# A change to a kernel

A Trainium2 kernel in Tile for eight cores. Each change is traced through the code before it is run; then its result is given, and at the end why.

## The inputs

The reference program's inputs, by name, type and shape, before any split over the cores:

~~~text
x: bfloat16 [32, 512, 512]
adj: bfloat16 [32, 512, 512]
L0_gnn_Wq: bfloat16 [512, 512]
L0_gnn_bq: bfloat16 [512]
L0_gnn_Wk: bfloat16 [512, 512]
L0_gnn_bk: bfloat16 [512]
L0_gnn_Wv: bfloat16 [512, 512]
L0_gnn_bv: bfloat16 [512]
L0_gnn_Wo: bfloat16 [512, 512]
L0_gnn_bo: bfloat16 [512]
L0_gnn_gamma: bfloat16 [512]
L0_gnn_beta: bfloat16 [512]
L1_gnn_fc_w: bfloat16 [512, 512]
L1_gnn_fc_b: bfloat16 [512]
L1_gnn_q_w: bfloat16 [1, 512]
L1_gnn_q_b: bfloat16 [1]
L1_gnn_k_w: bfloat16 [1, 512]
L1_gnn_k_b: bfloat16 [1]
~~~

## The kernel

This version passes the check below.

~~~python
import concourse.bass as bass
import concourse.tile as tile
from concourse import mybir
from concourse.libnrt import PhysicalAddress, get_dma_mask_from_physical
from concourse.masks import make_identity
from concourse.replica_groups import logical_to_physical_core_id
F32 = mybir.dt.float32
BF = mybir.dt.bfloat16
AF = mybir.ActivationFunctionType
ALU = mybir.AluOpType
PSUM = bass.MemoryType.PSUM
NB, N, D, H, DK = 4, 512, 512, 8, 64
LN_EPS, ADJ_MIN, NEG, SLOPE = 1e-5, 1e-8, 1e9, 0.01
CORE = ("core_a", "core_b", "hbm")
def input_shard_spec():
    return {"x": (CORE, None, None), "adj": (CORE, None, None)}
def kernel(tc, ins, outs):
    nc = tc.nc
    out = outs[0]
    recv = [nc.dram_tensor(f"recv{i}", [8, 128, D], BF) for i in range(4 * NB)]
    with (
        tc.sbuf_pool(name="const", bufs=1) as cp,
        tc.sbuf_pool(name="wnat", bufs=5) as wnp,
        tc.sbuf_pool(name="io", bufs=2) as iop,
        tc.sbuf_pool(name="l0", bufs=2) as l0,
        tc.sbuf_pool(name="l1", bufs=1) as l1,
        tc.sbuf_pool(name="ep", bufs=2) as ep,
        tc.sbuf_pool(name="mm", bufs=2) as mmp,
        tc.sbuf_pool(name="small", bufs=2) as sp,
        tc.tile_pool(name="psqk", bufs=2, space=PSUM) as psqk,
        tc.tile_pool(name="pspv", bufs=1, space=PSUM) as pspv,
        tc.tile_pool(name="psmp", bufs=2, space=PSUM) as psmp,
        tc.tile_pool(name="psmj", bufs=1, space=PSUM) as psmj,
        tc.collective(replica_groups=[list(range(8))], shared_outs=[r[:, :, :] for r in recv], sems=4 * NB) as cc,
    ):
        nc.scalar.preload_act_table_set("natural_log_exp_and_others")
        pid = nc.sync.partition_id()
        warm = cp.tile([128, 512], BF, name="warm")
        nc.vector.memset(warm[:], 0.0)
        wps = psqk.tile([128, 2, 512], F32, name="qk")
        for _ in range(12):
            nc.tensor.matmul(wps[:, 0, :], warm[:, 0:128], warm[:], start=True, stop=True)
        ident = cp.tile([128, 128], BF, name="ident")
        make_identity(nc, ident[:])
        def load_x(b):
            xs = iop.tile([128, 4, D], BF, name="xs")
            nc.sync.dma_start(out=xs[:], in_=ins["x"][b].rearrange("(t p) d -> p t d", p=128))
            return xs
        def load_a(b):
            aj = iop.tile([128, 4, N], BF, name="aj")
            nc.sync.dma_start(out=aj[:], in_=ins["adj"][b].rearrange("(t p) d -> p t d", p=128))
            return aj
        def load_w(name):
            w = wnp.tile([128, 4, D], BF, name="wnat")
            nc.sync.dma_start(out=w[:], in_=ins[name][:, :].rearrange("(t p) d -> p t d", p=128))
            return w
        def col_bias(src, name):
            t = cp.tile([128, 4], BF, name="cb_" + name)
            nc.sync.dma_start(out=t[:], in_=src.rearrange("(t p) -> p t", p=128))
            return t
        def row_bc(src, name):
            t = cp.tile([128, src.shape[0]], BF, name="rb_" + name)
            nc.sync.dma_start(out=t[:], in_=src.unsqueeze(0).broadcast_to([128, src.shape[0]]))
            return t
        def tr_chunk(pool, src, dst, j2, post=None):
            ps = pool.tile([128, 2, 512], BF, name="ps")
            for jj in range(2):
                for i in range(4):
                    j = 2 * j2 + jj
                    nc.tensor.transpose(ps[:, jj, i * 128:(i + 1) * 128], src[:, i, j * 128:(j + 1) * 128], ident[:])
            o = dst[:, 2 * j2:2 * j2 + 2, :]
            if post is None:
                nc.vector.tensor_copy(o, ps[:])
            else:
                post(o, ps[:], 2 * j2)
        def mm4(ps, lhs, rhs):
            for c in range(4):
                nc.tensor.matmul(ps, lhs(c), rhs(c), start=c == 0, stop=c == 3)
        wT = {}
        C = {}
        B = [dict() for _ in range(NB)]
        def prep_w(pool, key, w, post=None):
            t = cp.tile([128, 4, D], BF, name="T_" + key)
            wT[key] = t
            for j2 in range(2):
                tr_chunk(pool, w, t, j2, post)
                yield
        def proj(b, pool):
            s = B[b]
            s["xT"] = l0.tile([128, 4, N], BF, name="xT")
            for j2 in range(2):
                tr_chunk(pool, s["xs"], s["xT"], j2)
                yield
            s["qT"] = l0.tile([128, 4, N], BF, name="qT")
            s["kT"] = l0.tile([128, 4, N], BF, name="kT")
            s["V"] = V = l0.tile([128, 4, H, DK + 1], BF, name="V")
            nc.gpsimd.memset(V[:, :, :, DK:DK + 1], 1.0)
            s["ajT"] = l0.tile([128, 4, N], BF, name="ajT")
            def qk(o):
                for (w, dst, bias) in (("q", s["qT"], C["bq8"]), ("k", s["kT"], C["bkf"])):
                    ps = pool.tile([128, 512], F32, name="ps")
                    mm4(ps[:], lambda c: wT[w][:, c, o * 128:(o + 1) * 128], lambda c: s["xT"][:, c, :])
                    nc.scalar.activation(dst[:, o, :], ps[:], AF.Identity, bias=bias[:, o:o + 1])
                    yield
            yield from qk(0)
            for j2 in range(2):
                tr_chunk(pool, s["aj"], s["ajT"], j2, post=lambda o, i, j: nc.vector.tensor_scalar_max(o, i, ADJ_MIN))
                yield
            for t in range(4):
                ps = pool.tile([128, 512], F32, name="ps")
                mm4(ps[:], lambda c: s["xT"][:, c, t * 128:(t + 1) * 128], lambda c: wT["v"][:, c, :])
                nc.scalar.copy(V[:, t, :, 0:DK], ps[:].rearrange("p (h d) -> p h d", h=H))
                yield
            for o in range(1, 4):
                yield from qk(o)
        def attention(b):
            s = B[b]
            s["O"] = O = l0.tile([128, 4, D], BF, name="O")
            rall = sp.tile([128, H, 4], F32, name="rall")
            def pvs(hp, E):
                for e in range(2):
                    h = 2 * hp + e
                    pv = pspv.tile([128, 4, DK + 1], F32, name="pv")
                    for qt in range(4):
                        for kt in range(4):
                            nc.tensor.matmul(pv[:, qt, :], E[:, kt, e, qt * 128:(qt + 1) * 128], s["V"][:, kt, h, :], start=kt == 0, stop=kt == 3)
                        if qt == 1:
                            yield
                    nc.vector.reciprocal(rall[:, h, :], pv[:, :, DK])
                    nc.vector.tensor_tensor(O[:, :, h * DK:(h + 1) * DK], pv[:, :, 0:DK],
                                            rall[:, h, :].unsqueeze(2).broadcast_to([128, 4, DK]), ALU.mult)
                    yield
            prev = iter(())
            for hp in range(4):
                E = ep.tile([128, 4, 2, N], BF, name="E")
                for kt in range(4):
                    ps = psqk.tile([128, 2, 512], F32, name="qk")
                    for e in range(2):
                        r = slice(64 * e, 64 * e + 64)
                        nc.tensor.matmul(ps[:, e, :], s["kT"][r, hp, kt * 128:(kt + 1) * 128], s["qT"][r, hp, :], start=True, stop=True)
                    nc.scalar.activation(E[:, kt], ps[:], AF.Exp)
                    nc.vector.tensor_tensor(E[:, kt], E[:, kt], s["ajT"][:, kt, :].unsqueeze(1).broadcast_to([128, 2, N]), ALU.mult)
                    next(prev, None)
                    yield
                for _ in prev:
                    pass
                prev = pvs(hp, E)
            for _ in prev:
                yield
        def route(src, dst):
            a, d = logical_to_physical_core_id(src), logical_to_physical_core_id(dst)
            return get_dma_mask_from_physical(a, d), d
        def send(dst, src, sem):
            for arm in tc.SwitchCoreId([mybir.EngineType.Pool], n=128):
                rank, base = arm.logical % 8, arm.logical - arm.logical % 8
                mask, d = route(arm.logical, base)
                pa = PhysicalAddress.from_phys(d, node_id=arm.node_id_4)
                cc.remote_dma(dst[rank, :, :], src, remote_sem=sem, pid=pa.pnc, routing_id=pa.rid, dma_engine_mask=mask)
                if rank == 0:
                    inc = sum(bin(route(base + r, base)[0]).count("1") for r in range(8))
                    cc.wait_inc(sem, inc, acquire=[dst[:, :, :]])
        def post(b, pool):
            s = B[b]
            xe = l1.tile([128, 4, D], F32, name="xe")
            nc.gpsimd.tensor_tensor(xe[:], s["xs"][:], C["boe"][:].unsqueeze(1).broadcast_to([128, 4, D]), ALU.add)
            tm = l1.tile([128, 4, N], F32, name="tm")
            nc.gpsimd.tensor_scalar(tm[:], s["aj"][:], -1.0, NEG, ALU.add, ALU.mult)
            OT = l1.tile([128, 4, N], BF, name="OT")
            for j2 in range(2):
                tr_chunk(pool, s["O"], OT, j2)
                yield
            hh = l1.tile([128, 4, D], F32, name="hh")
            st = sp.tile([128, 4, 6], F32, name="st")
            mv = sp.tile([128, 4, 2], F32, name="mv")
            for t in range(4):
                ps = pool.tile([128, 512], F32, name="ps")
                mm4(ps[:], lambda c: OT[:, c, t * 128:(t + 1) * 128], lambda c: wT["o"][:, c, :])
                nc.vector.tensor_tensor(hh[:, t, :], ps[:], xe[:, t, :], ALU.add)
                nc.vector.bn_stats(st[:, t, :], hh[:, t, :])
                nc.vector.bn_aggr(mv[:, t, :], st[:, t, :])
                yield
            pl = pool.tile([128, 4, 4], F32, name="ps")
            for t in range(4):
                for c in range(8):
                    src = OT if c < 4 else s["xT"]
                    nc.tensor.matmul(pl[:, t, :], src[:, c % 4, t * 128:(t + 1) * 128], C["wv"][:, c, :], start=c == 0, stop=c == 7)
            rstd = sp.tile([128, 4], F32, name="rstd")
            nc.vector.tensor_scalar_add(rstd[:], mv[:, :, 1], LN_EPS)
            nc.scalar.activation(rstd[:], rstd[:], AF.Ln)
            nc.scalar.activation(rstd[:], rstd[:], AF.Exp, scale=-0.5)
            nmr = sp.tile([128, 4], F32, name="nmr")
            nc.vector.scalar_tensor_tensor(nmr[:], mv[:, :, 0], -1.0, rstd[:], ALU.mult, ALU.mult)
            qk1 = sp.tile([128, 4, 2], F32, name="qk1")
            nc.vector.tensor_tensor(qk1[:], pl[:, :, 0:2], C["hc"][:].unsqueeze(1).broadcast_to([128, 4, 2]), ALU.add)
            nc.vector.tensor_tensor(qk1[:], pl[:, :, 2:4], qk1[:], ALU.add)
            nc.vector.tensor_tensor(qk1[:], qk1[:], rstd[:].unsqueeze(2).broadcast_to([128, 4, 2]), ALU.mult)
            nc.vector.tensor_tensor(qk1[:], qk1[:], C["cst"][:].unsqueeze(1).broadcast_to([128, 4, 2]), ALU.add)
            kh = sp.tile([128, 2, 4], BF, name="kh")
            nc.vector.tensor_copy(kh[:, 0, :], qk1[:, :, 1])
            nc.vector.tensor_tensor(kh[:, 1, :], qk1[:, :, 1], kh[:, 0, :], ALU.subtract)
            yield
            kb = pool.tile([128, 512], F32, name="ps")
            for t in range(4):
                for i in range(2):
                    nc.tensor.matmul(kb[:, t * 128:(t + 1) * 128], kh[:, i, t:t + 1].broadcast_to([128, 128]), ident[:], start=i == 0, stop=i == 1)
            z = l1.tile([128, 4, D], BF, name="z")
            rs = l1.tile([128, 4, D], BF, name="rs")
            A = l1.tile([128, 4, N], BF, name="A")
            mx = sp.tile([128, 4], F32, name="mx")
            nm = sp.tile([128, 4], F32, name="nm")
            ss = sp.tile([128, 4], F32, name="ss")
            for t in range(4):
                kq = mmp.tile([128, N], F32, name="kq")
                nc.scalar.activation(kq[:], kb[:], AF.Identity, bias=qk1[:, t, 0:1])
                m = mmp.tile([128, N], F32, name="m")
                nc.vector.tensor_tensor_reduce(m[:], kq[:], tm[:, t, :], 1.0, -3.0e38, ALU.add, ALU.max, mx[:, t:t + 1])
                nc.vector.scalar_tensor_tensor(nm[:, t:t + 1], mx[:, t:t + 1], SLOPE, mx[:, t:t + 1], ALU.mult, ALU.max)
                nc.vector.tensor_scalar_mul(nm[:, t:t + 1], nm[:, t:t + 1], -1.0)
                nc.vector.scalar_tensor_tensor(m[:], m[:], SLOPE, m[:], ALU.mult, ALU.max)
                nc.scalar.activation(A[:, t, :], m[:], AF.Exp, bias=nm[:, t:t + 1], accum_out=ss[:, t:t + 1])
                nc.scalar.activation(z[:, t, :], hh[:, t, :], AF.Identity, bias=nmr[:, t:t + 1], scale=rstd[:, t:t + 1])
                nc.gpsimd.tensor_tensor(rs[:, t, :], z[:, t, :], C["gam"][:], ALU.mult)
                nc.gpsimd.tensor_tensor(rs[:, t, :], rs[:, t, :], C["c0"][:], ALU.add)
            rr = sp.tile([128, 4], F32, name="rr")
            nc.vector.reciprocal(rr[:], ss[:])
            yield
            AT = l1.tile([128, 4, N], BF, name="AT")
            for j2 in range(2):
                tr_chunk(pool, A, AT, j2)
                yield
            GT = l1.tile([128, 4, N], BF, name="GT")
            for hc in range(4):
                ps = pool.tile([128, 512], F32, name="ps")
                mm4(ps[:], lambda c: z[:, c, hc * 128:(hc + 1) * 128], lambda c: AT[:, c, :])
                nc.scalar.copy(GT[:, hc, :], ps[:])
                yield
            ob = iop.tile([128, 4, D], BF, name="ob")
            for t in range(4):
                ps = pool.tile([128, 512], F32, name="ps")
                mm4(ps[:], lambda c: GT[:, c, t * 128:(t + 1) * 128], lambda c: wT["f"][:, c, :])
                nc.vector.scalar_tensor_tensor(ob[:, t, :], ps[:], rr[:, t:t + 1], rs[:, t, :], ALU.mult, ALU.add)
                sl = slice(t * 128, (t + 1) * 128)
                sem = cc.sems[4 * b + t]
                send(recv[4 * b + t], ob[:, t, :], sem)
                nc.sync.dma_start(out=out[:, :, :].rearrange("(r b) n d -> r b n d", b=NB)[:, b, sl, :], in_=recv[4 * b + t][:, :, :], cond=pid == 0)
                yield
        def late_prep(pool):
            yield from prep_w(pool, "o", C["won"])
            yield from prep_w(pool, "f0", C["wfn"])
            gcf = cp.tile([128, 4], F32, name="gcf")
            nc.vector.tensor_copy(gcf[:], C["gc"][:])
            wT["f"] = cp.tile([128, 4, D], BF, name="T_f")
            for c in range(4):
                nc.gpsimd.tensor_scalar(wT["f"][:, c, :], wT["f0"][:, c, :], gcf[:, c:c + 1], 0.0, ALU.mult, ALU.add)
            ones = cp.tile([128, 1], BF, name="ones")
            nc.vector.memset(ones[:], 1.0)
            C["boe"] = boe = cp.tile([128, D], F32, name="boe")
            ps = pool.tile([128, 512], F32, name="ps")
            mm4(ps[:], lambda c: C["bv"][:, c:c + 1].broadcast_to([128, 128]), lambda c: wT["o"][:, c, :])
            nc.vector.tensor_tensor(boe[:], ps[:], C["bo"][:], ALU.add)
            yield
            C["c0"] = c0 = cp.tile([128, D], F32, name="c0")
            ps = pool.tile([128, 512], F32, name="ps")
            mm4(ps[:], lambda c: C["btc"][:, c:c + 1].broadcast_to([128, 128]), lambda c: wT["f0"][:, c, :])
            nc.vector.tensor_tensor(c0[:], ps[:], C["fcb"][:], ALU.add)
            nc.vector.tensor_tensor(c0[:], c0[:], C["bet"][:], ALU.add)
            yield
            C["wv"] = wv = cp.tile([128, 8, 4], BF, name="wv")
            C["hc"] = hc = cp.tile([128, 2], F32, name="hc")
            C["cst"] = cst = cp.tile([128, 2], F32, name="cst")
            wgb = wnp.tile([128, 2, D], F32, name="wnat")
            junk = cp.tile([128, D], F32, name="junk")
            msum = cp.tile([128, 2], F32, name="msum")
            tmp1 = cp.tile([128, 2], F32, name="tmp1")
            for i, nm in enumerate(("q", "k")):
                ps = pool.tile([128, 512], F32, name="ps")
                mm4(ps[:], lambda c: C["w1" + nm][:, c:c + 1].broadcast_to([128, 128]), lambda c: C["wfn"][:, c, :])
                w2 = sp.tile([128, D], F32, name="w2")
                nc.scalar.copy(w2[:], ps[:])
                nc.vector.scalar_tensor_tensor(junk[:], w2[:], 1.0, C["bet"][:], ALU.mult, ALU.mult, accum_out=cst[:, i:i + 1])
                nc.vector.scalar_tensor_tensor(wgb[:, i, :], w2[:], 1.0, C["gam"][:], ALU.mult, ALU.mult, accum_out=msum[:, i:i + 1])
                nc.vector.tensor_scalar_mul(msum[:, i:i + 1], msum[:, i:i + 1], 1.0 / D)
                nc.vector.tensor_scalar_sub(wgb[:, i, :], wgb[:, i, :], msum[:, i:i + 1])
                nc.vector.scalar_tensor_tensor(junk[:], C["wr" + nm][:], 1.0, C["fcb"][:], ALU.mult, ALU.mult, accum_out=tmp1[:, i:i + 1])
                nc.vector.tensor_tensor(cst[:, i:i + 1], cst[:, i:i + 1], tmp1[:, i:i + 1], ALU.add)
                nc.vector.tensor_tensor(cst[:, i:i + 1], cst[:, i:i + 1], C["b1" + nm][:], ALU.add)
                nc.vector.scalar_tensor_tensor(junk[:], wgb[:, i, :], 1.0, boe[:], ALU.mult, ALU.mult, accum_out=hc[:, i:i + 1])
                yield
            wgh = wnp.tile([128, 2, 2, D], BF, name="wnat")
            nc.vector.tensor_copy(wgh[:, 0], wgb[:])
            nc.vector.tensor_tensor(wgh[:, 1], wgb[:], wgh[:, 0], ALU.subtract)
            ps = pool.tile([128, 4, 4], F32, name="ps")
            for c in range(4):
                for v in range(4):
                    nc.tensor.matmul(ps[:, c, v:v + 1], wgh[0:1, v // 2, v % 2, c * 128:(c + 1) * 128], ones[0:1, :], start=True, stop=True)
            nc.vector.tensor_copy(wv[:, 4:8, :], ps[:])
            yield
            ps = pool.tile([128, 4, 2], F32, name="ps")
            for c in range(4):
                for n in range(8):
                    o, hl = n // 2, n % 2
                    nc.tensor.matmul(ps[:, c, :], C["won"][:, o, c * 128:(c + 1) * 128], wv[:, 4 + o, 2 * hl:2 * hl + 2], start=n == 0, stop=n == 7)
            nc.vector.tensor_copy(wv[:, 0:4, 0:2], ps[:])
            nc.vector.tensor_tensor(wv[:, 0:4, 2:4], ps[:], wv[:, 0:4, 0:2], ALU.subtract)
            yield
        def interleave(main, fillers):
            fillers = [[g, n, 0, 0.0] for g, n in fillers]
            steps = 20
            for k, _ in enumerate(main):
                for f in fillers:
                    want = (k + 1) * f[1] / steps
                    while f[2] < want:
                        next(f[0], None)
                        f[2] += 1
            for f in fillers:
                for _ in f[0]:
                    pass
        B[0]["xs"] = load_x(0)
        wqn = load_w("L0_gnn_Wq")
        wkn = load_w("L0_gnn_Wk")
        bq = col_bias(ins["L0_gnn_bq"][:], "bq")
        bk = col_bias(ins["L0_gnn_bk"][:], "bk")
        B[0]["aj"] = load_a(0)
        wvn = load_w("L0_gnn_Wv")
        C["bq8"] = cp.tile([128, 4], F32, name="bq8")
        nc.vector.tensor_scalar_mul(C["bq8"][:], bq[:], 0.125)
        C["bkf"] = cp.tile([128, 4], F32, name="bkf")
        nc.vector.tensor_copy(C["bkf"][:], bk[:])
        C["won"] = load_w("L0_gnn_Wo")
        C["wfn"] = load_w("L1_gnn_fc_w")
        C["bv"] = col_bias(ins["L0_gnn_bv"][:], "bv")
        C["gc"] = col_bias(ins["L0_gnn_gamma"][:], "gc")
        C["btc"] = col_bias(ins["L0_gnn_beta"][:], "btc")
        C["bo"] = row_bc(ins["L0_gnn_bo"][:], "bo")
        C["gam"] = row_bc(ins["L0_gnn_gamma"][:], "gam")
        C["bet"] = row_bc(ins["L0_gnn_beta"][:], "bet")
        C["fcb"] = row_bc(ins["L1_gnn_fc_b"][:], "fcb")
        for nm in ("q", "k"):
            C["w1" + nm] = col_bias(ins[f"L1_gnn_{nm}_w"][0], "w1" + nm)
            C["wr" + nm] = row_bc(ins[f"L1_gnn_{nm}_w"][0], "wr" + nm)
            C["b1" + nm] = row_bc(ins[f"L1_gnn_{nm}_b"][:], "b1" + nm)
        p0 = proj(0, psmp)
        next(p0)
        next(p0)
        for _ in prep_w(psmj, "q", wqn, lambda o, i, j: nc.vector.tensor_scalar_mul(o, i, 0.125)):
            pass
        for _ in prep_w(psmj, "k", wkn):
            pass
        for _ in range(4):
            next(p0)
        for _ in prep_w(psmj, "v", wvn):
            pass
        for _ in p0:
            pass
        for b in range(NB):
            fillers = [(late_prep(psmp), 10)] if b == 0 else [(post(b - 1, psmp), 18)]
            if b + 1 < NB:
                B[b + 1]["xs"] = load_x(b + 1)
                B[b + 1]["aj"] = load_a(b + 1)
                fillers.append((proj(b + 1, psmj), 16))
            interleave(attention(b), fillers)
        for _ in post(NB - 1, psmp):
            pass
~~~

## The check

Each version is built for the chip and then run in the instruction-level simulator with its race detector on. The run must end, and the outputs must be finite and agree with the reference within bounds. A version can fail by a data race, a semaphore race, a deadlock, NaN or inf, wrong values, a read of memory that it has not written, or a refusal by the build. The simulator fills memory that was never written with NaN and refuses most reads of bytes that still belong to an earlier tile. Tile gives a tile its slot at its first write; tiles of one tag take their slots in the order in which the code first writes them, while other ready work may be reordered; a deadlock over slots is found when the kernel is built.

## Change 1, to the kernel above

~~~diff
--- before.py
+++ after.py
@@ -20,10 +20,10 @@
     recv = [nc.dram_tensor(f"recv{i}", [8, 128, D], BF) for i in range(4 * NB)]
     with (
         tc.sbuf_pool(name="const", bufs=1) as cp,
-        tc.sbuf_pool(name="wnat", bufs=5) as wnp,
-        tc.sbuf_pool(name="io", bufs=2) as iop,
+        tc.sbuf_pool(name="io", bufs=3) as iop,
         tc.sbuf_pool(name="l0", bufs=2) as l0,
-        tc.sbuf_pool(name="l1", bufs=1) as l1,
+        tc.sbuf_pool(name="l1", bufs=2) as l1,
+        tc.sbuf_pool(name="hp", bufs=1) as hpool,
         tc.sbuf_pool(name="ep", bufs=2) as ep,
         tc.sbuf_pool(name="mm", bufs=2) as mmp,
         tc.sbuf_pool(name="small", bufs=2) as sp,
@@ -50,8 +50,8 @@
             aj = iop.tile([128, 4, N], BF, name="aj")
             nc.sync.dma_start(out=aj[:], in_=ins["adj"][b].rearrange("(t p) d -> p t d", p=128))
             return aj
-        def load_w(name):
-            w = wnp.tile([128, 4, D], BF, name="wnat")
+        def load_w(name, tag):
+            w = l1.tile([128, 4, D], BF, name=tag)
             nc.sync.dma_start(out=w[:], in_=ins[name][:, :].rearrange("(t p) d -> p t d", p=128))
             return w
         def col_bias(src, name):
@@ -115,9 +115,10 @@
                 yield from qk(o)
         def attention(b):
             s = B[b]
-            s["O"] = O = l0.tile([128, 4, D], BF, name="O")
-            rall = sp.tile([128, H, 4], F32, name="rall")
+            s["OT"] = OT = l0.tile([128, 4, N], BF, name="OT")
+            s["r"] = rall = sp.tile([128, H, 4], F32, name="rall")
             def pvs(hp, E):
+                O = l0.tile([128, 4, 128], BF, name="O")
                 for e in range(2):
                     h = 2 * hp + e
                     pv = pspv.tile([128, 4, DK + 1], F32, name="pv")
@@ -127,9 +128,14 @@
                         if qt == 1:
                             yield
                     nc.vector.reciprocal(rall[:, h, :], pv[:, :, DK])
-                    nc.vector.tensor_tensor(O[:, :, h * DK:(h + 1) * DK], pv[:, :, 0:DK],
+                    nc.vector.tensor_tensor(O[:, :, e * DK:(e + 1) * DK], pv[:, :, 0:DK],
                                             rall[:, h, :].unsqueeze(2).broadcast_to([128, 4, DK]), ALU.mult)
                     yield
+                ps = psmj.tile([128, 512], BF, name="ps")
+                for t in range(4):
+                    nc.tensor.transpose(ps[:, t * 128:(t + 1) * 128], O[:, t, :], ident[:])
+                nc.vector.tensor_copy(OT[:, hp, :], ps[:])
+                yield
             prev = iter(())
             for hp in range(4):
                 E = ep.tile([128, 4, 2, N], BF, name="E")
@@ -142,9 +148,9 @@
                     nc.vector.tensor_tensor(E[:, kt], E[:, kt], s["ajT"][:, kt, :].unsqueeze(1).broadcast_to([128, 2, N]), ALU.mult)
                     next(prev, None)
                     yield
-                for _ in prev:
+                old, prev = prev, pvs(hp, E)
+                for _ in old:
                     pass
-                prev = pvs(hp, E)
             for _ in prev:
                 yield
         def route(src, dst):
@@ -159,61 +165,63 @@
                 if rank == 0:
                     inc = sum(bin(route(base + r, base)[0]).count("1") for r in range(8))
                     cc.wait_inc(sem, inc, acquire=[dst[:, :, :]])
-        def post(b, pool):
+        def post_a(b, pool):
             s = B[b]
-            xe = l1.tile([128, 4, D], F32, name="xe")
-            nc.gpsimd.tensor_tensor(xe[:], s["xs"][:], C["boe"][:].unsqueeze(1).broadcast_to([128, 4, D]), ALU.add)
-            tm = l1.tile([128, 4, N], F32, name="tm")
-            nc.gpsimd.tensor_scalar(tm[:], s["aj"][:], -1.0, NEG, ALU.add, ALU.mult)
-            OT = l1.tile([128, 4, N], BF, name="OT")
-            for j2 in range(2):
-                tr_chunk(pool, s["O"], OT, j2)
-                yield
-            hh = l1.tile([128, 4, D], F32, name="hh")
-            st = sp.tile([128, 4, 6], F32, name="st")
-            mv = sp.tile([128, 4, 2], F32, name="mv")
-            for t in range(4):
-                ps = pool.tile([128, 512], F32, name="ps")
-                mm4(ps[:], lambda c: OT[:, c, t * 128:(t + 1) * 128], lambda c: wT["o"][:, c, :])
-                nc.vector.tensor_tensor(hh[:, t, :], ps[:], xe[:, t, :], ALU.add)
-                nc.vector.bn_stats(st[:, t, :], hh[:, t, :])
-                nc.vector.bn_aggr(mv[:, t, :], st[:, t, :])
-                yield
+            OT = s["OT"]
             pl = pool.tile([128, 4, 4], F32, name="ps")
             for t in range(4):
                 for c in range(8):
                     src = OT if c < 4 else s["xT"]
                     nc.tensor.matmul(pl[:, t, :], src[:, c % 4, t * 128:(t + 1) * 128], C["wv"][:, c, :], start=c == 0, stop=c == 7)
+            qk1 = sp.tile([128, 4, 2], F32, name="qk1")
+            nc.vector.tensor_tensor(qk1[:], pl[:, :, 0:2], C["hc"][:].unsqueeze(1).broadcast_to([128, 4, 2]), ALU.add)
+            nc.vector.tensor_tensor(qk1[:], pl[:, :, 2:4], qk1[:], ALU.add)
+            yield
+            hh = hpool.tile([128, 4, D], F32, name="hh")
+            st = sp.tile([128, 4, 6], F32, name="st")
+            mv = sp.tile([128, 4, 2], F32, name="mv")
+            for t in range(4):
+                xe = mmp.tile([128, D], F32, name="xe")
+                nc.gpsimd.tensor_tensor(xe[:], s["xs"][:, t, :], C["boe"][:], ALU.add)
+                ps = pool.tile([128, 512], F32, name="ps")
+                mm4(ps[:], lambda c: OT[:, c, t * 128:(t + 1) * 128], lambda c: wT["o"][:, c, :])
+                nc.vector.tensor_tensor(hh[:, t, :], ps[:], xe[:], ALU.add)
+                nc.vector.bn_stats(st[:, t, :], hh[:, t, :])
+                nc.vector.bn_aggr(mv[:, t, :], st[:, t, :])
+                yield
             rstd = sp.tile([128, 4], F32, name="rstd")
             nc.vector.tensor_scalar_add(rstd[:], mv[:, :, 1], LN_EPS)
             nc.scalar.activation(rstd[:], rstd[:], AF.Ln)
             nc.scalar.activation(rstd[:], rstd[:], AF.Exp, scale=-0.5)
             nmr = sp.tile([128, 4], F32, name="nmr")
-            nc.vector.scalar_tensor_tensor(nmr[:], mv[:, :, 0], -1.0, rstd[:], ALU.mult, ALU.mult)
-            qk1 = sp.tile([128, 4, 2], F32, name="qk1")
-            nc.vector.tensor_tensor(qk1[:], pl[:, :, 0:2], C["hc"][:].unsqueeze(1).broadcast_to([128, 4, 2]), ALU.add)
-            nc.vector.tensor_tensor(qk1[:], pl[:, :, 2:4], qk1[:], ALU.add)
             nc.vector.tensor_tensor(qk1[:], qk1[:], rstd[:].unsqueeze(2).broadcast_to([128, 4, 2]), ALU.mult)
             nc.vector.tensor_tensor(qk1[:], qk1[:], C["cst"][:].unsqueeze(1).broadcast_to([128, 4, 2]), ALU.add)
             kh = sp.tile([128, 2, 4], BF, name="kh")
             nc.vector.tensor_copy(kh[:, 0, :], qk1[:, :, 1])
             nc.vector.tensor_tensor(kh[:, 1, :], qk1[:, :, 1], kh[:, 0, :], ALU.subtract)
+            nc.vector.scalar_tensor_tensor(nmr[:], mv[:, :, 0], -1.0, rstd[:], ALU.mult, ALU.mult)
             yield
             kb = pool.tile([128, 512], F32, name="ps")
             for t in range(4):
                 for i in range(2):
                     nc.tensor.matmul(kb[:, t * 128:(t + 1) * 128], kh[:, i, t:t + 1].broadcast_to([128, 128]), ident[:], start=i == 0, stop=i == 1)
-            z = l1.tile([128, 4, D], BF, name="z")
-            rs = l1.tile([128, 4, D], BF, name="rs")
-            A = l1.tile([128, 4, N], BF, name="A")
+            kbs = hpool.tile([128, N], F32, name="kbs")
+            nc.scalar.copy(kbs[:], kb[:])
+            s["z"] = z = l1.tile([128, 4, D], BF, name="z")
+            s["rs"] = rs = l1.tile([128, 4, D], BF, name="rs")
+            s["A"] = A = l1.tile([128, 4, N], BF, name="A")
             mx = sp.tile([128, 4], F32, name="mx")
             nm = sp.tile([128, 4], F32, name="nm")
             ss = sp.tile([128, 4], F32, name="ss")
-            for t in range(4):
+            s["rr"] = rr = sp.tile([128, 4], F32, name="rr")
+            yield
+            for t in range(4):
+                tm = mmp.tile([128, N], F32, name="tm")
+                nc.gpsimd.tensor_scalar(tm[:], s["aj"][:, t, :], -1.0, NEG, ALU.add, ALU.mult)
                 kq = mmp.tile([128, N], F32, name="kq")
-                nc.scalar.activation(kq[:], kb[:], AF.Identity, bias=qk1[:, t, 0:1])
+                nc.scalar.activation(kq[:], kbs[:], AF.Identity, bias=qk1[:, t, 0:1])
                 m = mmp.tile([128, N], F32, name="m")
-                nc.vector.tensor_tensor_reduce(m[:], kq[:], tm[:, t, :], 1.0, -3.0e38, ALU.add, ALU.max, mx[:, t:t + 1])
+                nc.vector.tensor_tensor_reduce(m[:], kq[:], tm[:], 1.0, -3.0e38, ALU.add, ALU.max, mx[:, t:t + 1])
                 nc.vector.scalar_tensor_tensor(nm[:, t:t + 1], mx[:, t:t + 1], SLOPE, mx[:, t:t + 1], ALU.mult, ALU.max)
                 nc.vector.tensor_scalar_mul(nm[:, t:t + 1], nm[:, t:t + 1], -1.0)
                 nc.vector.scalar_tensor_tensor(m[:], m[:], SLOPE, m[:], ALU.mult, ALU.max)
@@ -221,29 +229,42 @@
                 nc.scalar.activation(z[:, t, :], hh[:, t, :], AF.Identity, bias=nmr[:, t:t + 1], scale=rstd[:, t:t + 1])
                 nc.gpsimd.tensor_tensor(rs[:, t, :], z[:, t, :], C["gam"][:], ALU.mult)
                 nc.gpsimd.tensor_tensor(rs[:, t, :], rs[:, t, :], C["c0"][:], ALU.add)
-            rr = sp.tile([128, 4], F32, name="rr")
-            nc.vector.reciprocal(rr[:], ss[:])
-            yield
-            AT = l1.tile([128, 4, N], BF, name="AT")
-            for j2 in range(2):
-                tr_chunk(pool, A, AT, j2)
-                yield
-            GT = l1.tile([128, 4, N], BF, name="GT")
-            for hc in range(4):
+                nc.vector.reciprocal(rr[:, t:t + 1], ss[:, t:t + 1])
+                yield
+        def post_b(b, pool):
+            s = B[b]
+            z, rs, A, rr = s["z"], s["rs"], s["A"], s["rr"]
+            AT, GT = {}, {}
+            def tr(t):
+                ps = pool.tile([128, 4, 128], BF, name="ps")
+                for c in range(4):
+                    nc.tensor.transpose(ps[:, c, :], A[:, t, c * 128:(c + 1) * 128], ident[:])
+                AT[t] = l0.tile([128, 4, 128], BF, name="AT")
+                nc.vector.tensor_copy(AT[t][:], ps[:])
+            def gt(t):
+                ps = pool.tile([128, 4, 128], F32, name="ps")
+                for hc in range(4):
+                    mm4(ps[:, hc, :], lambda c: z[:, c, hc * 128:(hc + 1) * 128], lambda c: AT[t][:, c, :])
+                GT[t] = l0.tile([128, 4, 128], BF, name="GT")
+                nc.scalar.copy(GT[t][:], ps[:])
+            def fin(t):
                 ps = pool.tile([128, 512], F32, name="ps")
-                mm4(ps[:], lambda c: z[:, c, hc * 128:(hc + 1) * 128], lambda c: AT[:, c, :])
-                nc.scalar.copy(GT[:, hc, :], ps[:])
-                yield
-            ob = iop.tile([128, 4, D], BF, name="ob")
-            for t in range(4):
-                ps = pool.tile([128, 512], F32, name="ps")
-                mm4(ps[:], lambda c: GT[:, c, t * 128:(t + 1) * 128], lambda c: wT["f"][:, c, :])
-                nc.vector.scalar_tensor_tensor(ob[:, t, :], ps[:], rr[:, t:t + 1], rs[:, t, :], ALU.mult, ALU.add)
+                mm4(ps[:], lambda c: GT[t][:, c, :], lambda c: wT["f"][:, c, :])
+                ob = iop.tile([128, D], BF, name="ob")
+                nc.vector.scalar_tensor_tensor(ob[:], ps[:], rr[:, t:t + 1], rs[:, t, :], ALU.mult, ALU.add)
                 sl = slice(t * 128, (t + 1) * 128)
-                sem = cc.sems[4 * b + t]
-                send(recv[4 * b + t], ob[:, t, :], sem)
+                send(recv[4 * b + t], ob[:], cc.sems[4 * b + t])
                 nc.sync.dma_start(out=out[:, :, :].rearrange("(r b) n d -> r b n d", b=NB)[:, b, sl, :], in_=recv[4 * b + t][:, :, :], cond=pid == 0)
-                yield
+            for k in range(6):
+                if k < 4:
+                    tr(k)
+                    yield
+                if 1 <= k <= 4:
+                    gt(k - 1)
+                    yield
+                if k >= 2:
+                    fin(k - 2)
+                    yield
         def late_prep(pool):
             yield from prep_w(pool, "o", C["won"])
             yield from prep_w(pool, "f0", C["wfn"])
@@ -268,14 +289,14 @@
             C["wv"] = wv = cp.tile([128, 8, 4], BF, name="wv")
             C["hc"] = hc = cp.tile([128, 2], F32, name="hc")
             C["cst"] = cst = cp.tile([128, 2], F32, name="cst")
-            wgb = wnp.tile([128, 2, D], F32, name="wnat")
-            junk = cp.tile([128, D], F32, name="junk")
+            wgb = l1.tile([128, 2, D], F32, name="rs")
+            junk = mmp.tile([128, D], F32, name="kq")
             msum = cp.tile([128, 2], F32, name="msum")
             tmp1 = cp.tile([128, 2], F32, name="tmp1")
             for i, nm in enumerate(("q", "k")):
                 ps = pool.tile([128, 512], F32, name="ps")
                 mm4(ps[:], lambda c: C["w1" + nm][:, c:c + 1].broadcast_to([128, 128]), lambda c: C["wfn"][:, c, :])
-                w2 = sp.tile([128, D], F32, name="w2")
+                w2 = mmp.tile([128, D], F32, name="m")
                 nc.scalar.copy(w2[:], ps[:])
                 nc.vector.scalar_tensor_tensor(junk[:], w2[:], 1.0, C["bet"][:], ALU.mult, ALU.mult, accum_out=cst[:, i:i + 1])
                 nc.vector.scalar_tensor_tensor(wgb[:, i, :], w2[:], 1.0, C["gam"][:], ALU.mult, ALU.mult, accum_out=msum[:, i:i + 1])
@@ -286,7 +307,7 @@
                 nc.vector.tensor_tensor(cst[:, i:i + 1], cst[:, i:i + 1], C["b1" + nm][:], ALU.add)
                 nc.vector.scalar_tensor_tensor(junk[:], wgb[:, i, :], 1.0, boe[:], ALU.mult, ALU.mult, accum_out=hc[:, i:i + 1])
                 yield
-            wgh = wnp.tile([128, 2, 2, D], BF, name="wnat")
+            wgh = l1.tile([128, 2, 2, D], BF, name="A")
             nc.vector.tensor_copy(wgh[:, 0], wgb[:])
             nc.vector.tensor_tensor(wgh[:, 1], wgb[:], wgh[:, 0], ALU.subtract)
             ps = pool.tile([128, 4, 4], F32, name="ps")
@@ -303,31 +324,29 @@
             nc.vector.tensor_copy(wv[:, 0:4, 0:2], ps[:])
             nc.vector.tensor_tensor(wv[:, 0:4, 2:4], ps[:], wv[:, 0:4, 0:2], ALU.subtract)
             yield
-        def interleave(main, fillers):
-            fillers = [[g, n, 0, 0.0] for g, n in fillers]
-            steps = 20
+        def interleave(main, fillers, steps=20):
+            fillers = [[g, n, 0] for g, n in fillers]
             for k, _ in enumerate(main):
                 for f in fillers:
-                    want = (k + 1) * f[1] / steps
-                    while f[2] < want:
+                    while f[2] < (k + 1) * f[1] / steps:
                         next(f[0], None)
                         f[2] += 1
             for f in fillers:
                 for _ in f[0]:
                     pass
         B[0]["xs"] = load_x(0)
-        wqn = load_w("L0_gnn_Wq")
-        wkn = load_w("L0_gnn_Wk")
+        wqn = load_w("L0_gnn_Wq", "A")
+        wkn = load_w("L0_gnn_Wk", "A")
         bq = col_bias(ins["L0_gnn_bq"][:], "bq")
         bk = col_bias(ins["L0_gnn_bk"][:], "bk")
         B[0]["aj"] = load_a(0)
-        wvn = load_w("L0_gnn_Wv")
+        wvn = load_w("L0_gnn_Wv", "z")
         C["bq8"] = cp.tile([128, 4], F32, name="bq8")
         nc.vector.tensor_scalar_mul(C["bq8"][:], bq[:], 0.125)
         C["bkf"] = cp.tile([128, 4], F32, name="bkf")
         nc.vector.tensor_copy(C["bkf"][:], bk[:])
-        C["won"] = load_w("L0_gnn_Wo")
-        C["wfn"] = load_w("L1_gnn_fc_w")
+        C["won"] = load_w("L0_gnn_Wo", "z")
+        C["wfn"] = load_w("L1_gnn_fc_w", "rs")
         C["bv"] = col_bias(ins["L0_gnn_bv"][:], "bv")
         C["gc"] = col_bias(ins["L0_gnn_gamma"][:], "gc")
         C["btc"] = col_bias(ins["L0_gnn_beta"][:], "btc")
@@ -339,25 +358,32 @@
             C["w1" + nm] = col_bias(ins[f"L1_gnn_{nm}_w"][0], "w1" + nm)
             C["wr" + nm] = row_bc(ins[f"L1_gnn_{nm}_w"][0], "wr" + nm)
             C["b1" + nm] = row_bc(ins[f"L1_gnn_{nm}_b"][:], "b1" + nm)
-        p0 = proj(0, psmp)
-        next(p0)
-        next(p0)
-        for _ in prep_w(psmj, "q", wqn, lambda o, i, j: nc.vector.tensor_scalar_mul(o, i, 0.125)):
-            pass
-        for _ in prep_w(psmj, "k", wkn):
-            pass
-        for _ in range(4):
+        def load(b):
+            if b < NB:
+                B[b]["xs"] = load_x(b)
+                B[b]["aj"] = load_a(b)
+        def chain(*gens):
+            for g in gens:
+                yield from g
+        with tc.manual_schedule(engines={mybir.EngineType.PE}):
+            p0 = proj(0, psmp)
             next(p0)
-        for _ in prep_w(psmj, "v", wvn):
-            pass
-        for _ in p0:
-            pass
-        for b in range(NB):
-            fillers = [(late_prep(psmp), 10)] if b == 0 else [(post(b - 1, psmp), 18)]
-            if b + 1 < NB:
-                B[b + 1]["xs"] = load_x(b + 1)
-                B[b + 1]["aj"] = load_a(b + 1)
-                fillers.append((proj(b + 1, psmj), 16))
-            interleave(attention(b), fillers)
-        for _ in post(NB - 1, psmp):
-            pass
+            next(p0)
+            for _ in prep_w(psmj, "q", wqn, lambda o, i, j: nc.vector.tensor_scalar_mul(o, i, 0.125)):
+                pass
+            for _ in prep_w(psmj, "k", wkn):
+                pass
+            for _ in range(4):
+                next(p0)
+            for _ in prep_w(psmj, "v", wvn):
+                pass
+            load(1)
+            load(2)
+            interleave(attention(0), [(chain(p0, late_prep(psmp)), 20), (proj(1, psmj), 16)])
+            interleave(attention(1), [(post_a(0, psmp), 11), (proj(2, psmj), 16)])
+            load(3)
+            interleave(attention(2), [(chain(post_b(0, psmp)), 12), (post_a(1, psmp), 11), (proj(3, psmj), 16)])
+            interleave(attention(3), [(chain(post_b(1, psmp)), 12), (post_a(2, psmp), 11)])
+            interleave(post_a(3, psmp), [(post_b(2, psmj), 12)], 11)
+            for _ in post_b(3, psmp):
+                pass
~~~

### Trace

1. Hunks in order.
- Pools: `wnat` is removed, `io` goes to 3 buffers, `l1` to 2, and `hp` (1 buffer) is new.
- `load_w` takes a tag and draws from `l1`.
- `attention`: `O` becomes [128,4,128] per head pair. `OT` moves to `l0` and is filled by transposes through `psmj`. `pvs` gains a fifth yield.
- `post` splits into `post_a` and `post_b`. `xe` and `tm` become per-t tiles in `mmp`, `kb` is copied to `kbs`, and `AT`/`GT` become per-t tiles in `l0`.
- `late_prep`: `wgb`, `wgh`, `junk` and `w2` borrow the tags `rs`, `A`, `kq` and `m`.
- `interleave` takes `steps`.
- Top level: PE is under `manual_schedule`, and `p0` is no longer drained before `attention(0)`. Its rest runs as `chain(p0, late_prep(psmp))` with count 20.

2. Space. `wnat` gave back 20 KiB. `l1` was 48 KiB; it is now 24, plus 10 for `hp`. `l0` grows by about 6, `io` by 3 and `mm` by 8; `w2` and `junk` give back 6. The net is a drop of about 23 KiB. PSUM: `psqk` 2×2 banks, `pspv` 1, `psmp` 2, `psmj` 1, which is 8 of the 8 banks that the Trainium skill's PSUM page gives. Both fit.

3. Tags in `l1`, two slots each.
- `A`: Wq, Wk, `wgh`, A(0), A(1), and so on. Wq is done when `prep_w` "q" has been traced, before `wgh`. A(0) needs Wk, A(1) needs `wgh`, and A(2) in `attention(3)` needs A(0), whose last reader is `post_b(0)` in `attention(2)`.
- `z`: Wv, Wo, z(0), z(1). Wo's last reader is in `late_prep`, drained with `attention(0)`.
- `rs`: Wfc, `wgb`, rs(0), rs(1). Both early users end in `late_prep`.

Every release precedes the next claim in the traced order, so no slot cycle appears here.

4. Tags in `l0` and `io`. xT(2) needs xT(0), which `post_a(0)` reads in `pl`. In `attention(1)` the `post_a(0)` filler comes first in the list, and its first `next` emits all of `pl` before `proj(2)` begins. xs(3) needs xs(0): `load(3)` stands after `interleave(attention(1), ...)`, which drains `post_a(0)`. OT(2) needs OT(0), also finished there. No cycle.

5. PSUM groups in `gt`. Four groups share one bank, in `ps[:, hc, :]`. Each is opened and closed by `mm4` before the next one starts. The Trainium skill's PSUM page says that a group's first matmul clears bits and not data, and no closed group is accumulated onto again, so the values survive. The `OT` transposes write a bf16 [128,512] tile with unit step and even runs, which that page allows.

6. New operands. `xe` and `tm` are made on Pool from SBUF inputs. `kbs` is a ScalarE copy out of PSUM. `rr[:, t:t + 1]` is written after `ss[:, t:t + 1]` on each trip, and `post_b(b)` starts only after `post_a(b)` was drained, so `s["z"]`, `s["rs"]`, `s["A"]` and `s["rr"]` exist. These are legal. How `manual_schedule` is built is not shown; its name and its set suggest that PE keeps the written order.

7. Order of `p0` against `attention(0)`. Is everything that attention reads traced before its read? The yields of `proj` in order: 1 and 2 are xT; 3 and 4 are `qk(0)` (q, then k); 5 and 6 are ajT; 7 to 10 are V for t=0..3; 11 and 12 are `qk(1)`; 13 and 14 are `qk(2)`; 15 and 16 are `qk(3)`. Before attention there are two `next(p0)` and then `for _ in range(4): next(p0)`, six in all. So xT, qT[:,0], kT[:,0] and ajT are written. V and qT/kT chunks 1 to 3 are not.

8. Pace. The filler has count 20 and steps is 20, so `while f[2] < (k + 1) * f[1] / steps` gives one `next` after each main step k.
- k=0 is hp=0, kt=0: it reads qT[:,0] and kT[:,0], both written. Then yield 7 (V0) runs.
- k=1, 2, 3 end hp=0, followed by yields 8, 9 and 10 (V1, V2, V3).
- k=4 is hp=1, kt=0. It first emits `nc.tensor.matmul(ps[:, e, :], s["kT"][r, hp, kt * 128:(kt + 1) * 128], s["qT"][r, hp, :], ...)` with hp=1. At this point `p0` has made ten yields, so `yield from qk(1)` has not started. The fillers run only after the main step.

Nobody has written kT[:,1,0:128] or qT[:,1,:] yet.

9. Following it on. After k=4 comes yield 11, which writes qT[:,1]. k=5 is hp=1, kt=1: qT[:,1] is now written, but kT[:,1] is not. After k=5 comes yield 12, which writes kT[:,1]. k=6 and k=7 read written data. For hp=2, k=8, eight filler steps have been done and `qk(2)` is yields 13 and 14, steps 7 and 8: just in time. For hp=3, k=12, steps 9 and 10 are past. V is complete before `next(prev, None)` first reads it at k=4. So exactly hp=1 with kt=0 and 1 is early.

10. Could the scheduler mend it? Tile's dependencies follow the traced order. A read traced before the write makes the later `nc.scalar.activation(dst[:, o, :], ...)` wait for that read, never the other way round. Does another filler write those bytes? `proj(1, psmj)` claims the second `qT` and `kT` slots, so it does not. Do the slots hold earlier data? B[0]'s `qT` and `kT` are the first tiles of their tags in `l0`, so chunk 1 is memory that was never written.

11. Consequence. The simulator fills such memory with NaN. The score matmul takes it as an operand, and `AF.Exp` and the row sums would carry it into heads 2 and 3 of batch 0. The first event is the matmul's read of unwritten bytes; NaN follows from it. No cycle arises, since the late writes only wait on the early reads.

12. Remaining places. `attention(1)` to `attention(3)` start after their `proj` was drained by the end loop of `interleave`. `late_prep` begins at filler step 11, after `p0` is exhausted. Each send takes its own semaphore, `cc.sems[4 * b + t]`, as before. Nothing there comes earlier.

13. Weighing. The early read at hp=1, kt=0 of batch 0 is certain on every schedule and is the only fault found. It may be reported as an unwritten read or as NaN; the direct fault is the read. The forecast is a failure by a read of memory never written, with NaN as the nearest alternative.

Verdict before the run: it reads memory that it has not written, or goes out of bounds (chance of passing: 4 in 100).

### Result

The version read memory that it had not written, or went out of bounds.

~~~text
concourse.bass_interp.WorkerFailure: Worker process crashed during simulation: 1 (exit code 1), 2 (exit code 1), 3 (exit code 1), 4 (exit code 1), 5 (exit code 1), 6 (exit code 1), 7 (exit code 1), 8 (exit code 1)
Worker 1 raised RuntimeError: Attempt to read data for sbuf tensor kT_270 (id: 36) accessed memory that's uninitialized
(The other workers' errors are in this exception's `raised`, and on stderr.)
~~~

## Trying a fix

Steps 8 to 10 found it: `kT_270` in Worker 1's message matches B[0]'s `kT`, read at hp=1, kt=0 before `qk(1)` is traced. V and `qk(1)` need six `next(p0)` before main step 4, where four run. Two more must stand after `prep_w` "v".

~~~diff
--- before.py
+++ after.py
@@ -378,4 +378,6 @@
             for _ in prep_w(psmj, "v", wvn):
                 pass
+            for _ in range(2):
+                next(p0)
             load(1)
             load(2)
~~~

V0 and V1 are now traced before attention(0); steps k=0 to 3 add V2, V3, qT[:,1] and kT[:,1], all before k=4. Chunks 2 and 3 follow after k=4 to 7, before hp=2 and hp=3. Eight steps of p0 and ten of late_prep fit the count of 20. No tile or slot is added. The remaining risk is a later fault that the early stop hid, such as one in the manual schedule or the sends. Chance of passing: 87 in 100.

The patched version passed the check.

The pass confirms that tracing `qk(1)` before k=4 cures the fault; the slot and send order held too, while a chip was not tried. The patch moves V for t=0 and 1 ahead of `attention(0)`, so those two steps no longer interleave with it. "Two more must stand after `prep_w` "v"" is too strong: a filler count of 26 or more on the `chain(p0, late_prep(psmp))` entry would also give at least six steps before k=4, while 21 to 25 give only five.

## Why change 1 failed

The deciding rule is that a matmul's operand needs a write traced before the read; that unwritten memory may as a rule not be read comes from the check and the message, the traced order from step 10. Before the change, `for _ in p0: pass` drained the projection ahead of every attention step and so protected these reads. By the code's order a chip would multiply whatever bytes SBUF holds there (not run).

The trace in hindsight. Step 8 decided it by counting the yields of `p0` against the main steps, and step 9 holds as well. The remark in step 6 on `manual_schedule` rests on its name, a guess, but the finding does not need it: step 10 argues from traced order. The result settles the doubt of step 13, unwritten read or NaN: the simulator stopped at the read. The patched version keeps the tag reuse, slot order and `gt` bank sharing of steps 3 to 5, so those held in the simulator.

To carry over. When a producer generator that used to be drained is moved into an interleaved filler, count its yields against the consumer's steps and check that each chunk is emitted before the main step that reads it, at the filler's actual pace.
